# A change to a kernel

A Trainium2 kernel in Tile for eight cores. Each change is traced through the code before it is run; then its result is given, and at the end why.

## The inputs

From the reference program:

~~~python
kernel_name = 'mk_prb_d1_jaxref_r8_3da866'
~~~

The reference program's inputs, by name, type and shape, before any split over the cores:

~~~text
L0_attn_x: bfloat16 [16, 256, 128]
L0_attn_in_proj_w: bfloat16 [4, 384, 128]
L0_attn_in_proj_b: bfloat16 [4, 384]
L0_attn_out_proj_w: bfloat16 [4, 128, 128]
L0_attn_out_proj_b: bfloat16 [4, 128]
L0_attn_ffn1_w: bfloat16 [4, 512, 128]
L0_attn_ffn1_b: bfloat16 [4, 512]
L0_attn_ffn2_w: bfloat16 [4, 128, 512]
L0_attn_ffn2_b: bfloat16 [4, 128]
L0_attn_ln1_w: bfloat16 [4, 128]
L0_attn_ln1_b: bfloat16 [4, 128]
L0_attn_ln2_w: bfloat16 [4, 128]
L0_attn_ln2_b: bfloat16 [4, 128]
L0_attn_final_w: bfloat16 [128]
L0_attn_final_b: bfloat16 [128]
L0_ffn_router_prob: bfloat16 [4, 256, 4]
L0_ffn_norm_w: bfloat16 [128]
L0_ffn_norm_b: bfloat16 [128]
L0_ffn_q_w: bfloat16 [128, 128]
L0_ffn_q_b: bfloat16 [128]
L0_ffn_k_w: bfloat16 [128, 128]
L0_ffn_k_b: bfloat16 [128]
L0_ffn_v_w: bfloat16 [128, 128]
L0_ffn_v_b: bfloat16 [128]
L0_ffn_o_w: bfloat16 [128, 128]
L0_ffn_o_b: bfloat16 [128]
~~~

## The kernel

This version passes the check below. Lines that stand in the diff are not repeated here, as marked.

~~~python
import numpy as np
import ml_dtypes
from concourse import mybir
from concourse.mybir import ActivationFunctionType as AF
from concourse.mybir import AluOpType as ALU
BF = mybir.dt.bfloat16
F32 = mybir.dt.float32
AX = mybir.AxisListType.X
L, D, H, T, NB = 4, 128, 16, 256, 2
EPS = 1e-5
BIG = 1.0e30
def input_shard_spec():
    return {"L0_attn_x": (("core_a", "core_b", "hbm"), None, None)}
def _bf(a):
    return np.asarray(a, np.float32).astype(ml_dtypes.bfloat16)
def _constants():
    c = {}
    p = np.arange(128)
    c["ident"] = np.eye(128)
    km = np.zeros((128, 4, 256))
    for j in range(4):
        km[(p // 8) % 4 == j, j, :] = 1.0
    c["kmask"] = km
    sl = np.zeros((128, 128))
# ... lines 25 to 35 stand in the diff
            hi = _bf(v).astype(np.float64)
            mid = _bf(v - hi).astype(np.float64)
            lo = _bf(v - hi - mid).astype(np.float64)
            for r, part in enumerate((hi, mid, lo)):
                sr[32 * g + r, j] = part
                lc[32 * g + 4 + r, j] = part
            lc[32 * g + j, j] = 1.0
        for j in range(2):
            lcf[32 * g + j, j] = 1.0
    ml = np.zeros((128, 4, 128))
    mlt = np.zeros((128, 4, 128))
    idr = np.zeros((128, 4, 32))
    n = np.arange(128)
    for l in range(32):
        idr[p % 32 == l, :, l] = 1.0
# ... lines 51 to 57 stand in the diff
        a2 = a.reshape(128, -1)
        out[n] = (off, a.shape[1:])
        off += a2.shape[1]
        parts.append(_bf(a2))
    return np.ascontiguousarray(np.concatenate(parts, 1)), out
def kernel(tc, ins, outs):
    nc = tc.nc
    I = {k[3:]: v[tuple(slice(None) for _ in v.shape)] for k, v in ins.items()}
    out = outs[0][:, :, :]
    V, S, G, P, SY = nc.vector, nc.scalar, nc.gpsimd, nc.tensor, nc.sync
    carr, cofs = _constants()
    ctab = nc.inline_tensor(carr, name="ctab")
    c32 = np.zeros((128, 130), np.float32)
    c32[:, :128] = np.eye(128)
    for j in range(2):
# ... lines 73 to 98 stand in the diff
            if len(shp) == 2:
                v = v.rearrange("p (a b) -> p a b", a=shp[0])
            return v
# ... lines 102 to 399 stand in the diff
                    for kb in range(2):
                        P.matmul(pov[:, qb, h, :], pf[kb][:, h, 128 * qb:128 * qb + 128], vaf[2 * b + kb][:, h, :], start=(kb == 0), stop=(kb == 1))
            rc = sm.tile([128, 2, 8, 1], F32, tag="rcf", name="rcf")
# ... lines 403 to 415 stand in the diff
                m = 128 >> e
# ... lines 417 to 444 stand in the diff
~~~

## The check

Each version is built for the chip and then run in the instruction-level simulator with its race detector on. The run must end, and the outputs must be finite and agree with the reference within bounds. A version can fail by a data race, a semaphore race, a deadlock, NaN or inf, wrong values, a read of memory that it has not written, or a refusal by the build. The simulator fills memory that was never written with NaN and refuses most reads of bytes that still belong to an earlier tile. Tile gives a tile its slot at its first write; tiles of one tag take their slots in the order in which the code first writes them, while other ready work may be reordered; a deadlock over slots is found when the kernel is built.

## Change 1, to the kernel above

~~~diff
--- before.py
+++ after.py
@@ -25,11 +25,9 @@
     sr = np.zeros((128, 4, 256))
     lc = np.zeros((128, 4, 256))
     lcf = np.zeros((128, 2, 128))
-    m4 = np.zeros((128, 128))
     k = np.arange(256)
     for g in range(4):
         sl[32 * g:32 * g + 3] = 1.0
-        m4[:, 32 * g + 4:32 * g + 7] = 1.0
         for j in range(4):
             slope = np.float64(2.0 ** (-0.5 * (4 * g + j + 1)))
             v = (np.float32(slope) * k).astype(np.float64)
@@ -51,7 +49,7 @@
         for cc in range(4):
             ml[p % 32 == l, cc, :] = np.where(n < 32 * cc + l, -BIG, 0.0)
             mlt[p % 32 == l, cc, :] = np.where(n > 32 * cc + l, -BIG, 0.0)
-    c.update(sl=sl, sr=sr, lc=lc, lcf=lcf, m4=m4, ml=ml, mlt=mlt, idr=idr)
+    c.update(sl=sl, sr=sr, lc=lc, lcf=lcf, ml=ml, mlt=mlt, idr=idr)
     out, off = {}, 0
     parts = []
     for n, a in c.items():
@@ -73,26 +71,80 @@
         c32[(np.arange(128) // 16) % 2 == j, 128 + j] = 1.0
     ctab32 = nc.inline_tensor(c32, name="ctab32")
     from contextlib import ExitStack
+    import heapq
     with ExitStack() as es:
         con = es.enter_context(tc.sbuf_pool(name="con", bufs=1))
         wk = es.enter_context(tc.sbuf_pool(name="wk", bufs=2))
-        sm = es.enter_context(tc.sbuf_pool(name="sm", bufs=4))
-        pb = es.enter_context(tc.sbuf_pool(name="pb", bufs=2))
+        sm = es.enter_context(tc.sbuf_pool(name="sm", bufs=3))
+        pb = es.enter_context(tc.sbuf_pool(name="pb", bufs=1))
         ps = es.enter_context(tc.psum_pool(name="ps", bufs=3))
         pt_ = es.enter_context(tc.psum_pool(name="pt", bufs=3))
-        pm = es.enter_context(tc.psum_pool(name="pm", bufs=2))
+        pm = es.enter_context(tc.psum_pool(name="pm", bufs=1))
         def stile():
             return ps.tile([128, 512], F32, tag="s", name="s")
-        def ttile():
-            return pt_.tile([128, 512], F32, tag="t", name="t")
-        def mis(dt=F32):
-            return pm.tile([128, 512 if dt == F32 else 1024], dt, tag="mis", name="mis")
+        def ttile(dt=F32):
+            return pt_.tile([128, 512 if dt == F32 else 1024], dt, tag="t", name="t")
+        def mis(b, dt=F32):
+            return pm.tile([128, 512 if dt == F32 else 1024], dt, tag=f"mis{b}", name="mis")
         xin = con.tile([128, 4, 128], BF, name="xin")
+        ct = con.tile([128, carr.shape[1]], BF, name="ct")
+        vrow = con.tile([128, 128], BF, name="vrow")
+        wnat = [con.tile([128, 12, 128], BF, name=f"wnat{l}") for l in range(L)]
+        wfn = con.tile([128, 4, 128], BF, name="wfn")
+        ct32 = con.tile([128, 130], F32, name="ct32")
+        bc = con.tile([128, 12, 128], BF, name="bc")
+        nA = cofs["sl"][0]
+        V.memset(vrow[:], 0.0)
+        rows, n = {}, 0
+        vec = []
+        for nm, ap in (
+            ("ln1w", I["attn_ln1_w"]), ("ln1b", I["attn_ln1_b"]),
+            ("bi", I["attn_in_proj_b"].rearrange("l (c d) -> (l c) d", d=128)),
+            ("nw", I["ffn_norm_w"].rearrange("(o d) -> o d", o=1)),
+            ("nb", I["ffn_norm_b"].rearrange("(o d) -> o d", o=1)),
+            ("qb", I["ffn_q_b"].rearrange("(o d) -> o d", o=1)),
+            ("ln2w", I["attn_ln2_w"]), ("ln2b", I["attn_ln2_b"]),
+            ("b1", I["attn_ffn1_b"].rearrange("l (c d) -> (l c) d", d=128)),
+        ):
+            rows[nm] = n
+            vec.append((n, ap))
+            n += ap.shape[0]
+        def vload(eng, i):
+            r, ap = vec[i]
+            eng.dma_start(out=vrow[r:r + ap.shape[0], :], in_=ap)
+        def wload(eng, l, part):
+            w = wnat[l]
+            if part == 0:
+                eng.dma_start(out=w[:, 0:3, :], in_=I["attn_in_proj_w"][l].rearrange("(c o) d -> o c d", o=128))
+            elif part == 1:
+                eng.dma_start(out=w[:, 3, :], in_=I["attn_out_proj_w"][l])
+            elif part == 2:
+                eng.dma_start(out=w[:, 4:8, :], in_=I["attn_ffn1_w"][l].rearrange("(c o) d -> o c d", o=128))
+            else:
+                eng.dma_start(out=w[:, 8:12, :], in_=I["attn_ffn2_w"][l].rearrange("o (c d) -> o c d", d=128))
         SY.dma_start(out=xin[:], in_=I["attn_x"].rearrange("b (q p) d -> p (b q) d", p=128))
-        ct = con.tile([128, carr.shape[1]], BF, name="ct")
-        S.dma_start(out=ct[:], in_=ctab[:])
-        ct32 = con.tile([128, 130], F32, name="ct32")
-        S.dma_start(out=ct32[:], in_=ctab32[:])
+        S.dma_start(out=ct[:, 0:nA], in_=ctab[:, 0:nA])
+        wload(SY, 0, 0)
+        vload(S, 0)
+        vload(S, 1)
+        vload(S, 2)
+        for i in range(3, 9):
+            vload(G, i)
+        SY.dma_start(out=wfn[:, 0, :], in_=I["ffn_q_w"])
+        SY.dma_start(out=wfn[:, 1, :], in_=I["ffn_k_w"])
+        S.dma_start(out=ct[:, nA:], in_=ctab[:, nA:])
+        G.dma_start(out=ct32[:], in_=ctab32[:])
+        SY.dma_start(out=wfn[:, 2, :], in_=I["ffn_v_w"])
+        SY.dma_start(out=wfn[:, 3, :], in_=I["ffn_o_w"])
+        for part in (1, 2, 3):
+            wload(SY, 0, part)
+        for i, nm in ((8, "ffn_v_b"), (9, "ffn_o_b"), (10, "attn_final_w"), (11, "attn_final_b")):
+            G.dma_start(out=bc[:, i, :], in_=I[nm].rearrange("(o d) -> o d", o=1).broadcast_to([128, 128]))
+        G.dma_start(out=bc[:, 0:4, :], in_=I["attn_out_proj_b"].unsqueeze(0).broadcast_to([128, 4, 128]))
+        G.dma_start(out=bc[:, 4:8, :], in_=I["attn_ffn2_b"].unsqueeze(0).broadcast_to([128, 4, 128]))
+        for l in range(1, L):
+            for part in range(4):
+                wload(SY, l, part)
         def C(n):
             o, shp = cofs[n]
             v = ct[:, o:o + int(np.prod(shp))]
@@ -102,298 +154,289 @@
         ident = C("ident")
         nhalf = con.tile([128, 4], F32, name="nhalf")
         V.memset(nhalf[:], -0.5)
-        rows = {}
-        vrow = con.tile([128, 128], BF, name="vrow")
-        V.memset(vrow[:], 0.0)
-        n = 0
-        for nm, ap in (
-            ("bi", I["attn_in_proj_b"].rearrange("l (c d) -> (l c) d", d=128)),
-            ("b1", I["attn_ffn1_b"].rearrange("l (c d) -> (l c) d", d=128)),
-            ("ln1w", I["attn_ln1_w"]), ("ln1b", I["attn_ln1_b"]),
-            ("ln2w", I["attn_ln2_w"]), ("ln2b", I["attn_ln2_b"]),
-            ("nw", I["ffn_norm_w"].rearrange("(o d) -> o d", o=1)),
-            ("nb", I["ffn_norm_b"].rearrange("(o d) -> o d", o=1)),
-            ("qb", I["ffn_q_b"].rearrange("(o d) -> o d", o=1)),
-            ("kb", I["ffn_k_b"].rearrange("(o d) -> o d", o=1)),
-        ):
-            r = ap.shape[0]
-            SY.dma_start(out=vrow[n:n + r, :], in_=ap)
-            rows[nm] = n
-            n += r
-        vps = mis(BF)
-        P.transpose(vps[:, :128], vrow[:], ident)
+        m4 = [con.tile([128, 128], BF, name=f"m4_{i}") for i in range(4)]
+        m4f = [con.tile([128, 128], BF, name=f"m4f_{i}") for i in range(4)]
+        va = [con.tile([128, 16, 9], BF, name=f"va{i}") for i in range(4)]
+        vaf = [con.tile([128, 8, 17], BF, name=f"vaf{i}") for i in range(4)]
+        xfT = con.tile([128, 2, 256], F32, name="xfT")
+        oTf = [con.tile([128, 256], BF, name=f"oTf{b}") for b in range(NB)]
+        for i in range(4):
+            V.memset(m4[i][:], 0.0)
+            V.memset(m4[i][:].rearrange("p (g c) -> p g c", g=4)[:, :, 4:7], 1.0)
+            V.memset(va[i][:], 1.0)
+        for i in range(4):
+            V.memset(m4f[i][:], 0.0)
+            V.memset(vaf[i][:], 1.0)
+        V.memset(xfT[:], 0.0)
+        for b in range(NB):
+            V.memset(oTf[b][:], 0.0)
         vcol = con.tile([128, 128], F32, name="vcol")
-        V.tensor_copy(vcol[:], vps[:, :128])
         def col(nm, i=0):
             return vcol[:, rows[nm] + i:rows[nm] + i + 1]
         qs8 = float(8 ** -0.5)
         bqs = con.tile([128, 4], F32, name="bqs")
-        for l in range(L):
-            V.tensor_scalar(bqs[:, l:l + 1], col("bi", 3 * l), qs8, None, ALU.mult)
-        bc = con.tile([128, 16, 128], BF, name="bc")
-        G.dma_start(out=bc[:, 0:4, :], in_=I["attn_in_proj_b"][:, 256:384].unsqueeze(0).broadcast_to([128, 4, 128]))
-        G.dma_start(out=bc[:, 4:8, :], in_=I["attn_out_proj_b"].unsqueeze(0).broadcast_to([128, 4, 128]))
-        G.dma_start(out=bc[:, 8:12, :], in_=I["attn_ffn2_b"].unsqueeze(0).broadcast_to([128, 4, 128]))
-        for i, nm in enumerate(("ffn_v_b", "ffn_o_b", "attn_final_w", "attn_final_b")):
-            G.dma_start(out=bc[:, 12 + i, :], in_=I[nm].rearrange("(o d) -> o d", o=1).broadcast_to([128, 128]))
-        wnat = []
-        for l in range(L):
-            w = con.tile([128, 12, 128], BF, name=f"wnat{l}")
-            SY.dma_start(out=w[:, 0:3, :], in_=I["attn_in_proj_w"][l].rearrange("(c o) d -> o c d", o=128))
-            SY.dma_start(out=w[:, 3, :], in_=I["attn_out_proj_w"][l])
-            SY.dma_start(out=w[:, 4:8, :], in_=I["attn_ffn1_w"][l].rearrange("(c o) d -> o c d", o=128))
-            SY.dma_start(out=w[:, 8:12, :], in_=I["attn_ffn2_w"][l].rearrange("o (c d) -> o c d", d=128))
-            wnat.append(w)
-        wfn = con.tile([128, 4, 128], BF, name="wfn")
-        for i, nm in enumerate(("q", "k", "v", "o")):
-            SY.dma_start(out=wfn[:, i, :], in_=I[f"ffn_{nm}_w"])
-        wT = []
-        def prep_weights(l):
+        bcx = con.tile([128, 4, 128], F32, name="bcx")
+        wT = {}
+        def vec_setup():
+            vps = ttile(BF)
+            P.transpose(vps[:, :128], vrow[:], ident)
+            V.tensor_copy(vcol[:], vps[:, :128])
+            for l in range(L):
+                V.tensor_scalar(bqs[:, l:l + 1], col("bi", 3 * l), qs8, None, ALU.mult)
+        def prep_qkv(l):
             t = con.tile([128, 12, 128], BF, name=f"wT{l}")
+            wT[l] = t
             tv = t[:].rearrange("p a b -> p (a b)")
-            for c0 in (0, 6):
-                pt = mis(BF)
-                for c in range(6):
-                    P.transpose(pt[:, c * 128:(c + 1) * 128], wnat[l][:, c0 + c, :], ident)
-                S.copy(tv[:, c0 * 128:(c0 + 6) * 128], pt[:, 0:768])
-            wT.append(t)
-        m4 = [con.tile([128, 128], BF, name=f"m4_{i}") for i in range(4)]
-        m4f = [con.tile([128, 128], BF, name=f"m4f_{i}") for i in range(4)]
-        va = [con.tile([128, 16, 9], BF, name=f"va{i}") for i in range(4)]
-        vaf = [con.tile([128, 8, 17], BF, name=f"vaf{i}") for i in range(4)]
-        for i in range(4):
-            G.tensor_copy(m4[i][:], C("m4"))
-            G.memset(m4f[i][:], 0.0)
-            G.memset(va[i][:], 1.0)
-            G.memset(vaf[i][:], 1.0)
-        def stats(src, nb):
-            st = sm.tile([128, nb, 6], F32, tag=f"st{nb}", name="st")
-            mv = sm.tile([128, nb, 2], F32, tag=f"mv{nb}", name="mv")
-            rs = sm.tile([128, nb], F32, tag=f"rs{nb}", name="rs")
-            for i in range(nb):
+            pt = ttile(BF)
+            for c in range(3):
+                P.transpose(pt[:, c * 128:(c + 1) * 128], wnat[l][:, c, :], ident)
+            S.copy(tv[:, 0:384], pt[:, 0:384])
+        def prep_rest(l):
+            t = wT[l]
+            tv = t[:].rearrange("p a b -> p (a b)")
+            pt = ttile(BF)
+            for c in range(3, 8):
+                P.transpose(pt[:, (c - 3) * 128:(c - 2) * 128], wnat[l][:, c, :], ident)
+            V.tensor_copy(tv[:, 384:1024], pt[:, 0:640])
+            pt = ttile(BF)
+            for c in range(8, 12):
+                P.transpose(pt[:, (c - 8) * 128:(c - 7) * 128], wnat[l][:, c, :], ident)
+            S.copy(tv[:, 1024:1536], pt[:, 0:512])
+            bvb = wk.tile([128, 128], BF, tag="bvb", name="bvb")
+            G.tensor_copy(bvb[:], col("bi", 3 * l + 2).broadcast_to([128, 128]))
+            pt = ttile()
+            P.matmul(pt[:, 0:128], bvb[:], t[:, 3, :], start=True, stop=True)
+            V.tensor_tensor(bcx[:, l, :], pt[:, 0:128], bc[:, l, :], ALU.add)
+        def stats(src, b):
+            st = sm.tile([128, 2, 6], F32, tag=f"st{b}", name="st")
+            mv = sm.tile([128, 2, 2], F32, tag=f"mv{b}", name="mv")
+            rs = sm.tile([128, 2], F32, tag=f"rs{b}", name="rs")
+            for i in range(2):
                 V.bn_stats(st[:, i, :], src[:, i, :])
-            for i in range(nb):
+            for i in range(2):
                 V.bn_aggr(mv[:, i, :], st[:, i, :])
-            V.tensor_scalar(rs[:], mv[:, :, 1], EPS, None, ALU.add)
-            G.tensor_tensor(rs[:], rs[:], nhalf[:, 0:nb], ALU.pow)
+            G.tensor_scalar(rs[:], mv[:, :, 1], EPS, None, ALU.add)
+            G.tensor_tensor(rs[:], rs[:], nhalf[:, 0:2], ALU.pow)
             return mv, rs
+        def norm_T(src, b, wcol, bcol, tag):
+            mv, rs = stats(src, b)
+            nmr = sm.tile([128, 2], F32, tag=f"nmr{b}", name="nmr")
+            V.tensor_scalar(nmr[:], mv[:, :, 0], -1.0, None, ALU.mult)
+            G.tensor_tensor(nmr[:], nmr[:], rs[:], ALU.mult)
+            xh = wk.tile([128, 2, 128], BF, tag=f"xh{b}", name="xh")
+            G.tensor_scalar(xh[:, 0, :], src[:, 0, :], rs[:, 0:1], nmr[:, 0:1], ALU.mult, ALU.add)
+            S.activation(xh[:, 1, :], src[:, 1, :], AF.Identity, bias=nmr[:, 1:2], scale=rs[:, 1:2])
+            pt = mis(b, BF)
+            for i in (1, 0):
+                P.transpose(pt[:, i * 128:(i + 1) * 128], xh[:, i, :], ident)
+            xT = wk.tile([128, 256], BF, tag=f"xT{b}", name="xT")
+            V.tensor_scalar(xT[:], pt[:, 0:256], wcol, bcol, ALU.mult, ALU.add)
+            return xT
         x = [con.tile([128, 2, 128], F32, name=f"x{b}") for b in range(NB)]
         base = [con.tile([128, 2, 128], F32, name=f"base{b}") for b in range(NB)]
-        xnf = [con.tile([128, 2, 128], F32, name=f"xnf{b}") for b in range(NB)]
-        for b in range(NB):
+        def input_norm(b):
             xi = xin[:, 2 * b:2 * b + 2, :]
-            mv, rs = stats(xi, 2)
+            mv, rs = stats(xi, b)
             for i in range(2):
                 V.tensor_scalar(x[b][:, i, :], xi[:, i, :], mv[:, i, 0:1], rs[:, i:i + 1], ALU.subtract, ALU.mult)
-        def layer(l):
+        def RG(g):
+            return slice(32 * g, 32 * g + 32)
+        def skew(tiles, dt):
+            n_ = len(tiles)
+            for i in range(n_ + 2):
+                for st in range(3):
+                    if 0 <= i - st < n_:
+                        tiles[i - st][st]()
+                yield dt
+        def layer(b, l):
             W = wT[l]
-            for b in range(NB):
-                mv, rs = stats(x[b], 2)
-                xh = wk.tile([128, 2, 128], BF, tag="xh", name="xh")
-                for i in range(2):
-                    G.tensor_scalar(xh[:, i, :], x[b][:, i, :], mv[:, i, 0:1], rs[:, i:i + 1], ALU.subtract, ALU.mult)
-                xb = wk.tile([128, 2, 128], F32, tag="xb", name="xb")
-                G.tensor_tensor(xb[:], x[b][:], bc[:, 4 + l, :].unsqueeze(1).broadcast_to([128, 2, 128]), ALU.add)
-                pt = mis(BF)
-                for i in range(2):
-                    P.transpose(pt[:, i * 128:(i + 1) * 128], xh[:, i, :], ident)
-                xT = wk.tile([128, 256], BF, tag="xT", name="xT")
-                V.tensor_scalar(xT[:], pt[:, 0:256], col("ln1w", l), col("ln1b", l), ALU.mult, ALU.add)
-                pq = mis()
-                P.matmul(pq[:, 0:256], W[:, 0, :], xT[:], start=True, stop=True)
-                P.matmul(pq[:, 256:512], W[:, 1, :], xT[:], start=True, stop=True)
-                kT = wk.tile([128, 256], BF, tag="kT", name="kT")
-                S.activation(kT[:], pq[:, 256:512], AF.Identity, bias=col("bi", 3 * l + 1))
-                qT = wk.tile([128, 256], BF, tag="qT", name="qT")
-                S.activation(qT[:], pq[:, 0:256], AF.Identity, bias=bqs[:, l:l + 1], scale=qs8)
-                kx = wk.tile([128, 4, 256], BF, tag="kx", name="kx")
-                V.tensor_tensor(kx[:], kT[:].unsqueeze(1).broadcast_to([128, 4, 256]), C("kmask"), ALU.mult)
-                pv = mis()
-                for i in range(2):
-                    P.matmul(pv[:, i * 128:(i + 1) * 128], xT[:, i * 128:(i + 1) * 128], W[:, 2, :], start=True, stop=True)
-                for i in range(2):
-                    V.tensor_tensor(
-                        va[2 * b + i][:, :, 0:8],
-                        pv[:, i * 128:(i + 1) * 128].rearrange("p (h d) -> p h d", h=16),
-                        bc[:, l, :].rearrange("p (h d) -> p h d", h=16), ALU.add)
-                sl, sr, lc, ml, mlt, idr = (C(n_) for n_ in ("sl", "sr", "lc", "ml", "mlt", "idr"))
-                def RG(g):
-                    return slice(32 * g, 32 * g + 32)
-                steps = []
-                def s_tile(qb, g, jj):
-                    r = RG(g)
-                    nj = 4 if qb == 0 else 2
-                    js = slice(nj * jj, nj * jj + nj)
-                    kw = 128 * (qb + 1)
-                    st_ = {}
-                    def main():
-                        st_["t"] = stile()
-                        o = st_["o"] = st_["t"][:].rearrange("p (j k) -> p j k", j=nj)
-                        P.matmul(o, qT[r, 128 * qb:128 * qb + 128], kx[r, js, 0:kw], start=True, stop=False, skip_group_check=True)
-                    def aux():
-                        P.matmul(st_["o"], sl[r, :], sr[r, js, 0:kw], start=False, stop=True, skip_group_check=True)
-                    def mask():
-                        for c in range(4):
-                            P.matmul(st_["o"][:, :, kw - 128 + 32 * c:kw - 96 + 32 * c], ml[r, c, :], idr[r, 0:nj, :], start=False, stop=True, skip_group_check=True)
-                        V.tensor_reduce(m4[2 * b + qb][:, 32 * g + nj * jj:32 * g + nj * jj + nj], st_["o"], AX, ALU.max, negate=True)
-                    return main, aux, mask
-                def t_tile(kb, g, jj):
-                    r = RG(g)
-                    nj = 2 if kb == 0 else 4
-                    q0 = 128 * kb
-                    qw = 256 - q0
-                    st_ = {}
-                    def main():
-                        st_["t"] = ttile()
-                        st_["o"] = st_["t"][:].rearrange("p (j q) -> p j q", j=nj)
-                        for j in range(nj):
-                            P.matmul(st_["o"][:, j, :], kx[r, nj * jj + j, q0:q0 + 128], qT[r, q0:256], start=(j == 0), stop=False, skip_group_check=True)
-                    def aux():
-                        for j in range(nj):
-                            P.matmul(st_["o"][:, j, :], lc[r, nj * jj + j, q0:q0 + 128], R[r, q0:256], start=False, stop=True, skip_group_check=True)
-                    def mask():
-                        for c in range(4):
-                            P.matmul(st_["o"][:, :, 32 * c:32 * c + 32], mlt[r, c, :], idr[r, 0:nj, :], start=False, stop=True, skip_group_check=True)
-                        pk = p0 if kb == 0 else p1
-                        S.activation(pk[:, 4 * g + nj * jj:4 * g + nj * jj + nj, :], st_["o"], AF.Exp)
-                    return main, aux, mask
-                def run(tiles):
-                    n_ = len(tiles)
-                    for i in range(n_ + 2):
-                        for st in range(3):
-                            if 0 <= i - st < n_:
-                                tiles[i - st][st]()
-                run([s_tile(0, g, 0) for g in range(4)] + [s_tile(1, g, jj) for jj in range(2) for g in range(4)])
-                pr = mis(BF)
-                for i in range(2):
-                    P.transpose(pr[:, i * 128:(i + 1) * 128], m4[2 * b + i][:], ident)
-                R = wk.tile([128, 256], BF, tag="R", name="R")
-                V.tensor_copy(R[:], pr[:, 0:256])
-                p0 = pb.tile([128, 16, 256], BF, tag="p0", name="p0")
-                p1 = pb.tile([128, 16, 128], BF, tag="p1", name="p1")
-                run([t_tile(0, g, jj) for jj in range(2) for g in range(4)] + [t_tile(1, g, 0) for g in range(4)])
-                po = mis()
-                pov = po[:, 0:288].rearrange("p (q h d) -> p q h d", q=2, h=16)
-                for h in range(16):
-                    P.matmul(pov[:, 0, h, :], p0[:, h, 0:128], va[2 * b][:, h, :], start=True, stop=True)
-                for h in range(16):
-                    P.matmul(pov[:, 1, h, :], p0[:, h, 128:256], va[2 * b][:, h, :], start=True, stop=False)
-                    P.matmul(pov[:, 1, h, :], p1[:, h, :], va[2 * b + 1][:, h, :], start=False, stop=True)
-                rc = sm.tile([128, 2, 16, 1], F32, tag="rc", name="rc")
-                V.reciprocal(rc[:], pov[:, :, :, 8:9])
-                on = wk.tile([128, 2, 16, 8], BF, tag="on", name="on")
-                V.tensor_tensor(on[:], pov[:, :, :, 0:8], rc[:].broadcast_to([128, 2, 16, 8]), ALU.mult)
-                pt = mis(BF)
-                for i in range(2):
-                    P.transpose(pt[:, i * 128:(i + 1) * 128], on[:, i, :, :].rearrange("p h d -> p (h d)"), ident)
-                oT = wk.tile([128, 256], BF, tag="oT", name="oT")
-                S.copy(oT[:], pt[:, 0:256])
-                pa = mis()
-                for i in range(2):
-                    P.matmul(pa[:, i * 128:(i + 1) * 128], oT[:, i * 128:(i + 1) * 128], W[:, 3, :], start=True, stop=True)
-                V.tensor_tensor(x[b][:], pa[:, 0:256].rearrange("p (a d) -> p a d", a=2), xb[:], ALU.add)
-            for b in range(NB):
-                mv, rs = stats(x[b], 2)
-                xh = wk.tile([128, 2, 128], BF, tag="xh", name="xh2")
-                for i in range(2):
-                    G.tensor_scalar(xh[:, i, :], x[b][:, i, :], mv[:, i, 0:1], rs[:, i:i + 1], ALU.subtract, ALU.mult)
-                xb = wk.tile([128, 2, 128], F32, tag="xb", name="xb2")
-                G.tensor_tensor(xb[:], x[b][:], bc[:, 8 + l, :].unsqueeze(1).broadcast_to([128, 2, 128]), ALU.add)
-                pt = mis(BF)
-                for i in range(2):
-                    P.transpose(pt[:, i * 128:(i + 1) * 128], xh[:, i, :], ident)
-                xT = wk.tile([128, 256], BF, tag="xT", name="xT2")
-                V.tensor_scalar(xT[:], pt[:, 0:256], col("ln2w", l), col("ln2b", l), ALU.mult, ALU.add)
-                hT = wk.tile([128, 4, 256], BF, tag="hT", name="hT")
+            xT = norm_T(x[b], b, col("ln1w", l), col("ln1b", l), "xT")
+            yield 2.2
+            xb = wk.tile([128, 2, 128], F32, tag=f"xb{b}", name="xb")
+            pq = mis(b)
+            P.matmul(pq[:, 256:512], W[:, 1, :], xT[:], start=True, stop=True)
+            P.matmul(pq[:, 0:256], W[:, 0, :], xT[:], start=True, stop=True)
+            kT = wk.tile([128, 256], BF, tag=f"kT{b}", name="kT")
+            S.copy(kT[:], pq[:, 256:512])
+            qT = wk.tile([128, 256], BF, tag=f"qT{b}", name="qT")
+            S.activation(qT[:], pq[:, 0:256], AF.Identity, bias=bqs[:, l:l + 1], scale=qs8)
+            kx = wk.tile([128, 4, 256], BF, tag=f"kx{b}", name="kx")
+            V.tensor_tensor(kx[:], kT[:].unsqueeze(1).broadcast_to([128, 4, 256]), C("kmask"), ALU.mult)
+            yield 1.8
+            sl, sr, lc, ml, mlt, idr = (C(n_) for n_ in ("sl", "sr", "lc", "ml", "mlt", "idr"))
+            def s_tile(qb, g, jj):
+                r = RG(g)
+                nj = 4 if qb == 0 else 2
+                js = slice(nj * jj, nj * jj + nj)
+                kw = 128 * (qb + 1)
+                st_ = {}
+                def main():
+                    st_["t"] = stile()
+                    o = st_["o"] = st_["t"][:].rearrange("p (j k) -> p j k", j=nj)
+                    P.matmul(o, qT[r, 128 * qb:128 * qb + 128], kx[r, js, 0:kw], start=True, stop=False, skip_group_check=True)
+                def aux():
+                    P.matmul(st_["o"], sl[r, :], sr[r, js, 0:kw], start=False, stop=True, skip_group_check=True)
+                def mask():
+                    for c in range(4):
+                        P.matmul(st_["o"][:, :, kw - 128 + 32 * c:kw - 96 + 32 * c], ml[r, c, :], idr[r, 0:nj, :], start=False, stop=True, skip_group_check=True)
+                    V.tensor_reduce(m4[2 * b + qb][:, 32 * g + nj * jj:32 * g + nj * jj + nj], st_["o"], AX, ALU.max, negate=True)
+                return main, aux, mask
+            def t_tile(kb, g, jj):
+                r = RG(g)
+                nj = 2 if kb == 0 else 4
+                q0 = 128 * kb
+                st_ = {}
+                def main():
+                    st_["t"] = ttile()
+                    st_["o"] = st_["t"][:].rearrange("p (j q) -> p j q", j=nj)
+                    for j in range(nj):
+                        P.matmul(st_["o"][:, j, :], kx[r, nj * jj + j, q0:q0 + 128], qT[r, q0:256], start=(j == 0), stop=False, skip_group_check=True)
+                def aux():
+                    for j in range(nj):
+                        P.matmul(st_["o"][:, j, :], lc[r, nj * jj + j, q0:q0 + 128], R[r, q0:256], start=False, stop=True, skip_group_check=True)
+                def mask():
+                    for c in range(4):
+                        P.matmul(st_["o"][:, :, 32 * c:32 * c + 32], mlt[r, c, :], idr[r, 0:nj, :], start=False, stop=True, skip_group_check=True)
+                    pk = p0 if kb == 0 else p1
+                    S.activation(pk[:, 4 * g + nj * jj:4 * g + nj * jj + nj, :], st_["o"], AF.Exp)
+                return main, aux, mask
+            st_ = [s_tile(0, g, 0) for g in range(4)] + [s_tile(1, g, jj) for jj in range(2) for g in range(4)]
+            for k_, dt in enumerate(skew(st_, 0.62)):
+                if k_ == 4:
+                    pv = mis(b)
+                    for i in range(2):
+                        P.matmul(pv[:, i * 128:(i + 1) * 128], xT[:, i * 128:(i + 1) * 128], W[:, 2, :], start=True, stop=True)
+                    for i in range(2):
+                        S.copy(va[2 * b + i][:, :, 0:8], pv[:, i * 128:(i + 1) * 128].rearrange("p (h d) -> p h d", h=16))
+                yield dt
+            G.tensor_tensor(xb[:], x[b][:], bcx[:, l, :].unsqueeze(1).broadcast_to([128, 2, 128]), ALU.add)
+            pr = mis(b, BF)
+            for i in range(2):
+                P.transpose(pr[:, i * 128:(i + 1) * 128], m4[2 * b + i][:], ident)
+            R = wk.tile([128, 256], BF, tag=f"R{b}", name="R")
+            V.tensor_copy(R[:], pr[:, 0:256])
+            yield 0.8
+            p0 = pb.tile([128, 16, 256], BF, tag=f"p0{b}", name="p0")
+            p1 = pb.tile([128, 16, 128], BF, tag=f"p1{b}", name="p1")
+            yield from skew([t_tile(0, g, jj) for jj in range(2) for g in range(4)] + [t_tile(1, g, 0) for g in range(4)], 0.55)
+            po = mis(b)
+            pov = po[:, 0:288].rearrange("p (q h d) -> p q h d", q=2, h=16)
+            for h in range(16):
+                P.matmul(pov[:, 0, h, :], p0[:, h, 0:128], va[2 * b][:, h, :], start=True, stop=True)
+            for h in range(16):
+                P.matmul(pov[:, 1, h, :], p0[:, h, 128:256], va[2 * b][:, h, :], start=True, stop=False)
+                P.matmul(pov[:, 1, h, :], p1[:, h, :], va[2 * b + 1][:, h, :], start=False, stop=True)
+            rc = sm.tile([128, 2, 16, 1], F32, tag=f"rc{b}", name="rc")
+            V.reciprocal(rc[:], pov[:, :, :, 8:9])
+            on = wk.tile([128, 2, 16, 8], BF, tag=f"on{b}", name="on")
+            V.tensor_tensor(on[:], pov[:, :, :, 0:8], rc[:].broadcast_to([128, 2, 16, 8]), ALU.mult)
+            yield 1.3
+            pt = mis(b, BF)
+            for i in range(2):
+                P.transpose(pt[:, i * 128:(i + 1) * 128], on[:, i, :, :].rearrange("p h d -> p (h d)"), ident)
+            oT = wk.tile([128, 256], BF, tag=f"oT{b}", name="oT")
+            S.copy(oT[:], pt[:, 0:256])
+            pa = mis(b)
+            for i in range(2):
+                P.matmul(pa[:, i * 128:(i + 1) * 128], oT[:, i * 128:(i + 1) * 128], W[:, 3, :], start=True, stop=True)
+            V.tensor_tensor(x[b][:], pa[:, 0:256].rearrange("p (a d) -> p a d", a=2), xb[:], ALU.add)
+            yield 1.5
+            xT2 = norm_T(x[b], b, col("ln2w", l), col("ln2b", l), "xT2")
+            xb2 = wk.tile([128, 2, 128], F32, tag=f"xb{b}", name="xb2")
+            G.tensor_tensor(xb2[:], x[b][:], bc[:, 4 + l, :].unsqueeze(1).broadcast_to([128, 2, 128]), ALU.add)
+            yield 2.2
+            hT = wk.tile([128, 4, 256], BF, tag=f"hT{b}", name="hT")
+            for c in range(4):
+                if c % 2 == 0:
+                    ph = ttile()
+                pc = ph[:, (c % 2) * 256:(c % 2) * 256 + 256]
+                P.matmul(pc, W[:, 4 + c, :], xT2[:], start=True, stop=True)
+                S.activation(hT[:, c, :], pc, AF.Gelu, bias=col("b1", 4 * l + c))
+            yield 1.8
+            py = mis(b)
+            for i in range(2):
                 for c in range(4):
-                    if c % 2 == 0:
-                        ph = ttile()
-                    pc = ph[:, (c % 2) * 256:(c % 2) * 256 + 256]
-                    P.matmul(pc, W[:, 4 + c, :], xT[:], start=True, stop=True)
-                    S.activation(hT[:, c, :], pc, AF.Gelu, bias=col("b1", 4 * l + c))
-                py = mis()
-                for i in range(2):
-                    for c in range(4):
-                        P.matmul(py[:, i * 128:(i + 1) * 128], hT[:, c, i * 128:(i + 1) * 128], W[:, 8 + c, :], start=(c == 0), stop=(c == 3))
-                V.tensor_tensor(x[b][:], py[:, 0:256].rearrange("p (a d) -> p a d", a=2), xb[:], ALU.add)
+                    P.matmul(py[:, i * 128:(i + 1) * 128], hT[:, c, i * 128:(i + 1) * 128], W[:, 8 + c, :], start=(c == 0), stop=(c == 3))
+            V.tensor_tensor(x[b][:], py[:, 0:256].rearrange("p (a d) -> p a d", a=2), xb2[:], ALU.add)
+            yield 1.0
+        wfT = con.tile([128, 2, 128], BF, name="wfT")
         wfT32 = con.tile([128, 2, 128], F32, name="wfT32")
-        wfT = con.tile([128, 2, 128], BF, name="wfT")
-        xfT = con.tile([128, 2, 256], F32, name="xfT")
-        oTf = [con.tile([128, 256], BF, name=f"oTf{b}") for b in range(NB)]
         qf = con.tile([128, 512], F32, name="qf")
         kxf = con.tile([128, 2, 512], F32, name="kxf")
-        xfb = con.tile([128, 512], BF, name="xfb")
-        def f_setup():
-            pt = mis(BF)
+        xfb = con.tile([128, 2, 256], BF, name="xfb")
+        xnf = [con.tile([128, 2, 128], F32, name=f"xnf{b}") for b in range(NB)]
+        def f_weights():
+            pt = ttile(BF)
             for c in range(4):
                 P.transpose(pt[:, c * 128:(c + 1) * 128], wfn[:, c, :], ident)
-            V.tensor_copy(wfT32[:], pt[:, 0:256].rearrange("p (a b) -> p a b", a=2))
-            V.tensor_copy(wfT[:], pt[:, 256:512].rearrange("p (a b) -> p a b", a=2))
-            G.memset(xfT[:], 0.0)
-            for b in range(NB):
-                G.memset(oTf[b][:], 0.0)
-            px = mis()
-            for b in range(NB):
-                mv, rs = stats(x[b], 2)
-                for i in range(2):
-                    G.tensor_scalar(xnf[b][:, i, :], x[b][:, i, :], mv[:, i, 0:1], rs[:, i:i + 1], ALU.subtract, ALU.mult)
-                G.tensor_tensor(base[b][:], x[b][:], xin[:, 2 * b:2 * b + 2, :], ALU.add)
-                G.tensor_tensor(base[b][:], base[b][:], bc[:, 15, :].unsqueeze(1).broadcast_to([128, 2, 128]), ALU.add)
-                for e in range(4):
-                    m = 128 >> e
-                    pp = slice(64 * (e % 2), 64 * (e % 2) + 64)
-                    V.tensor_tensor(base[b][pp, e // 2, 0:m], base[b][pp, e // 2, 0:m], bc[pp, 13, 0:m], ALU.add)
-                for i in range(2):
-                    P.transpose(px[:, (2 * b + i) * 128:(2 * b + i + 1) * 128], xnf[b][:, i, :], ct32[:, 0:128])
-            pxv = px[:].rearrange("p (b t) -> p b t", b=2)
+            V.tensor_copy(wfT32[:].rearrange("p a b -> p (a b)"), pt[:, 0:256])
+            V.tensor_copy(wfT[:].rearrange("p a b -> p (a b)"), pt[:, 256:512])
+        def f_norm(b):
+            mv, rs = stats(x[b], b)
+            for i in range(2):
+                V.tensor_scalar(xnf[b][:, i, :], x[b][:, i, :], mv[:, i, 0:1], rs[:, i:i + 1], ALU.subtract, ALU.mult)
+            G.tensor_tensor(base[b][:], x[b][:], xin[:, 2 * b:2 * b + 2, :], ALU.add)
+            G.tensor_tensor(base[b][:], base[b][:], bc[:, 11, :].unsqueeze(1).broadcast_to([128, 2, 128]), ALU.add)
+            for e in range(4):
+                m = 128 >> e
+                pp = slice(64 * (e % 2), 64 * (e % 2) + 64)
+                G.tensor_tensor(base[b][pp, e // 2, 0:m], base[b][pp, e // 2, 0:m], bc[pp, 9, 0:m], ALU.add)
+        def f_branch(b):
+            t0 = 256 * b
+            lcf = C("lcf")
+            px = ttile()
+            for i in range(2):
+                P.transpose(px[:, i * 128:(i + 1) * 128], xnf[b][:, i, :], ct32[:, 0:128])
             for e in range(4):
                 m = 128 >> e
                 ts_ = slice(64 * e, 64 * e + 64)
-                V.tensor_scalar(xfT[0:m, :, ts_], pxv[0:m, :, ts_], col("nw")[0:m, :], col("nb")[0:m, :], ALU.mult, ALU.add)
-            xf2 = xfT[:].rearrange("p b t -> p (b t)")
-            V.tensor_copy(xfb[:], xf2)
-            pq = mis()
-            P.matmul(pq[:], wfT32[:, 0, :], xf2, start=True, stop=True)
-            V.tensor_scalar(qf[:], pq[:], col("qb"), float(128 ** -0.5), ALU.add, ALU.mult)
-            pk = mis()
-            P.matmul(pk[:], wfT32[:, 1, :], xf2, start=True, stop=True)
+                V.tensor_scalar(xfT[0:m, b, ts_], px[0:m, ts_], col("nw")[0:m, :], col("nb")[0:m, :], ALU.mult, ALU.add)
+            S.copy(xfb[:, b, :], xfT[:, b, :])
+            yield 1.2
+            pq = ttile()
+            P.matmul(pq[:, 0:256], wfT32[:, 0, :], xfT[:, b, :], start=True, stop=True)
+            P.matmul(pq[:, 256:512], wfT32[:, 1, :], xfT[:, b, :], start=True, stop=True)
+            V.tensor_scalar(qf[:, t0:t0 + 256], pq[:, 0:256], col("qb"), float(128 ** -0.5), ALU.add, ALU.mult)
             for j in range(2):
-                V.tensor_scalar(kxf[:, j, :], pk[:], col("kb"), ct32[:, 128 + j:129 + j], ALU.add, ALU.mult)
-            pv = mis()
-            for i in range(4):
-                P.matmul(pv[:, i * 128:(i + 1) * 128], xfb[:, i * 128:(i + 1) * 128], wfT[:, 0, :], start=True, stop=True)
-            for i in range(4):
+                S.activation(kxf[:, j, t0:t0 + 256], pq[:, 256:512], AF.Copy, scale=ct32[:, 128 + j:129 + j])
+            pv = ttile()
+            for i in range(2):
+                P.matmul(pv[:, i * 128:(i + 1) * 128], xfb[:, b, i * 128:(i + 1) * 128], wfT[:, 0, :], start=True, stop=True)
+            for i in range(2):
                 V.tensor_tensor(
-                    vaf[i][:, :, 0:16], pv[:, i * 128:(i + 1) * 128].rearrange("p (h d) -> p h d", h=8),
-                    bc[:, 12, :].rearrange("p (h d) -> p h d", h=8), ALU.add)
-        def f_attn(b):
-            lcf = C("lcf")
-            t0 = 256 * b
+                    vaf[2 * b + i][:, :, 0:16], pv[:, i * 128:(i + 1) * 128].rearrange("p (h d) -> p h d", h=8),
+                    bc[:, 8, :].rearrange("p (h d) -> p h d", h=8), ALU.add)
+            yield 1.5
             for qb in range(2):
                 for g in range(4):
                     t = stile()
-                    r = slice(32 * g, 32 * g + 32)
+                    r = RG(g)
                     o = t[:].rearrange("p (j k) -> p j k", j=2)
                     P.matmul(o, qf[r, t0 + 128 * qb:t0 + 128 * qb + 128], kxf[r, :, t0:t0 + 256], start=True, stop=True)
                     V.tensor_reduce(m4f[2 * b + qb][:, 32 * g:32 * g + 2], o, AX, ALU.max, negate=True)
-            pr = mis(BF)
+                    yield 0.6
+            pr = ttile(BF)
             for i in range(2):
                 P.transpose(pr[:, i * 128:(i + 1) * 128], m4f[2 * b + i][:], ident)
             R = wk.tile([128, 256], BF, tag="Rf", name="Rf")
             V.tensor_copy(R[:], pr[:, 0:256])
+            yield 0.8
             pf = []
             for kb in range(2):
                 pk = pb.tile([128, 8, 256], BF, tag=f"pf{kb}", name="pf")
                 pf.append(pk)
                 for g in range(4):
                     t = ttile()
-                    r = slice(32 * g, 32 * g + 32)
+                    r = RG(g)
                     for j in range(2):
                         o = t[:, j * 256:j * 256 + 256]
                         P.matmul(o, kxf[r, j, t0 + 128 * kb:t0 + 128 * kb + 128], qf[r, t0:t0 + 256], start=(j == 0), stop=False, skip_group_check=True)
+                    for j in range(2):
+                        o = t[:, j * 256:j * 256 + 256]
                         P.matmul(o, lcf[r, j, :], R[r, :], start=False, stop=True, skip_group_check=True)
                     S.activation(pk[:, 2 * g:2 * g + 2, :], t[:].rearrange("p (j k) -> p j k", j=2), AF.Exp)
-            po = mis()
+                    yield 0.55
+            po = ttile()
             pov = po[:, 0:272].rearrange("p (q h d) -> p q h d", q=2, h=8)
             for qb in range(2):
                 for h in range(8):
@@ -403,13 +446,14 @@
             V.reciprocal(rc[:], pov[:, :, :, 16:17])
             on = wk.tile([128, 2, 8, 16], BF, tag="onf", name="onf")
             V.tensor_tensor(on[:], pov[:, :, :, 0:16], rc[:].broadcast_to([128, 2, 8, 16]), ALU.mult)
-            pt = mis(BF)
+            yield 1.3
+            pt = ttile(BF)
             for i in range(2):
                 P.transpose(pt[:, i * 128:(i + 1) * 128], on[:, i, :, :].rearrange("p h d -> p (h d)"), ident)
             for e in range(4):
                 m = 128 >> e
                 V.tensor_copy(oTf[b][0:m, 64 * e:64 * e + 64], pt[0:m, 64 * e:64 * e + 64])
-            pa = mis()
+            pa = ttile()
             for i in range(2):
                 P.matmul(pa[:, i * 128:(i + 1) * 128], oTf[b][:, i * 128:(i + 1) * 128], wfT[:, 1, :], start=True, stop=True)
             for e in range(4):
@@ -417,28 +461,66 @@
                 pp = slice(64 * (e % 2), 64 * (e % 2) + 64)
                 o = (e // 2) * 128
                 V.tensor_tensor(base[b][pp, e // 2, 0:m], pa[pp, o:o + m], base[b][pp, e // 2, 0:m], ALU.add)
-        prep_weights(0)
-        f_setup()
-        layer(0)
-        for l in range(1, L):
-            prep_weights(l)
-            if l <= 2:
-                f_attn(l - 1)
-            layer(l)
-        mine = con.tile([128, 4, 128], BF, name="mine")
-        for b in range(NB):
-            mv, rs = stats(x[b], 2)
-            xh = wk.tile([128, 2, 128], F32, tag="xfin", name="xfin")
-            for i in range(2):
-                V.tensor_scalar(xh[:, i, :], x[b][:, i, :], mv[:, i, 0:1], rs[:, i:i + 1], ALU.subtract, ALU.mult)
-            V.tensor_tensor(xh[:], xh[:], bc[:, 14, :].unsqueeze(1).broadcast_to([128, 2, 128]), ALU.mult)
-            V.tensor_tensor(mine[:, 2 * b:2 * b + 2, :], xh[:], base[b][:], ALU.add)
-        every = con.tile([128, 8, 512], BF, name="every")
-        with tc.collective(replica_groups=[list(range(8))], shared_outs=[every[:]], sems=1) as cc:
-            (recv,) = cc.sems
-            inc = cc.remote_dma_broadcast_einops(every[:], mine[:].rearrange("p a d -> p (a d)"), remote_sem=recv, repeat="R p f -> S p R f")
-            cc.wait_inc(recv, inc, acquire=[every[:]])
-        ov = out.rearrange("(r b) (q p) d -> p r (b q) d", r=8, p=128)
-        ev = every[:].rearrange("p r (k d) -> p r k d", d=128)
-        SY.dma_start(out=ov[:, 0:4], in_=ev[:, 0:4])
-        S.dma_start(out=ov[:, 4:8], in_=ev[:, 4:8])
+            yield 1.5
+        every = [con.tile([128, 8, 256], BF, name=f"every{b}") for b in range(NB)]
+        ov = out.rearrange("(r b) (q p) d -> b p r q d", r=8, p=128)
+        def finish(b):
+            mv, rs = stats(x[b], b)
+            mine = con.tile([128, 2, 128], BF, name=f"mine{b}")
+            xc = wk.tile([128, 2, 128], F32, tag="xfin", name="xfin")
+            for i in range(2):
+                V.scalar_tensor_tensor(xc[:, i, :], x[b][:, i, :], mv[:, i, 0:1], bc[:, 10, :], ALU.subtract, ALU.mult)
+            for i in range(2):
+                V.scalar_tensor_tensor(mine[:, i, :], xc[:, i, :], rs[:, i:i + 1], base[b][:, i, :], ALU.mult, ALU.add)
+            with tc.collective(replica_groups=[list(range(8))], shared_outs=[every[b][:]], sems=1) as cc:
+                (recv,) = cc.sems
+                inc = cc.remote_dma_broadcast_einops(every[b][:], mine[:].rearrange("p a d -> p (a d)"), remote_sem=recv, repeat="R p f -> S p R f")
+                cc.wait_inc(recv, inc, acquire=[every[b][:]])
+            ev = every[b][:].rearrange("p r (k d) -> p r k d", d=128)
+            SY.dma_start(out=ov[b, :, :, 0], in_=ev[:, :, 0])
+            S.dma_start(out=ov[b, :, :, 1], in_=ev[:, :, 1])
+            yield 8
+        def stream0():
+            input_norm(0)
+            yield 1.5
+            prep_qkv(0)
+            vec_setup()
+            yield 1.0
+            for l in range(L):
+                k_ = 0
+                for dt in layer(0, l):
+                    k_ += 1
+                    if l == 0 and k_ == 8:
+                        prep_rest(0)
+                    if l + 1 < L and k_ == 18:
+                        prep_qkv(l + 1)
+                    if l + 1 < L and k_ == 22:
+                        prep_rest(l + 1)
+                    yield dt
+            yield from finish(0)
+        def stream1():
+            yield 1.0
+            input_norm(1)
+            yield 1.5
+            f_weights()
+            yield 1.0
+            f_norm(1)
+            yield 2.0
+            yield from f_branch(1)
+            for l in range(L):
+                yield from layer(1, l)
+            yield from finish(1)
+        def stream2():
+            yield 2.6
+            f_norm(0)
+            yield 30.0
+            for dt in f_branch(0):
+                yield dt * 2.5
+        heap = [(0.0, i, s) for i, s in enumerate((stream0(), stream1(), stream2()))]
+        heapq.heapify(heap)
+        while heap:
+            t, i, s = heapq.heappop(heap)
+            try:
+                heapq.heappush(heap, (t + next(s), i, s))
+            except StopIteration:
+                pass
~~~

### Trace

1. The hunks in order.
 - Constants: `m4` leaves the table, so `ct` shrinks.
 - Pools: `sm` 4 to 3, `pb` 2 to 1, `pm` 2 to 1 with tags `mis0` and `mis1`; `ttile` takes a dtype.
 - Loads: `ct` in two parts, `vrow` rows reordered without `kb`, `bc` 16 to 12 rows, weights spread over queues.
 - Setup: V memsets, `vec_setup`, `prep_qkv`, `prep_rest`, new `bcx` and `bvb`.
 - `stats` and `norm_T`: GpSimd and ScalarE forms.
 - `layer(b, l)` becomes a generator with tags per batch; k and v biases go.
 - `f_setup`/`f_attn` become `f_weights`, `f_norm`, `f_branch`, per batch.
 - `finish(b)`: two collectives, `every0` and `every1`. A heap interleaves three streams.

2. PSUM. `ps` has 3 banks, `pt` 3, and `mis0` plus `mis1` one each: 8 banks. A BF tile of 1024 and an F32 tile of 512 are both 2 KiB. This fits the eight banks exactly.

3. SBUF growth from tags per batch. `ct` is 128+1024+128+1024+1024+256+512+512+128 = 4736 BF elements, 9472 bytes. `con` comes to roughly 75 KB with `every`, `wnat` and `wT`. `pb` is 2·8192 + 2·4096 + 2·4096 = 32768. `wk` is about 8.7 KB × 2 batches × 2 bufs, plus a few KB. The sum is near 150 KB against roughly 208 KB, far from the limit.

4. Setup reads. Does anything read a column of `ct` under a wrong name? `nA = cofs["sl"][0]` is 128+1024 = 1152, because `ident` and `kmask` precede `update(sl=...)`. The two DMAs cover 0:1152 and 1152:4736. `C("m4")` has no remaining user: the memset of 0.0 and the one of 1.0 on columns 4:7 of each group rebuild it.

5. `vrow` rows: 4+4+12+1+1+1+4+4+16 = 47, and the rest is zeroed by `V.memset(vrow[:], 0.0)`, emitted before the DMAs. `rows` is keyed by name, and every `col` name exists; `kb` is no longer asked for. `bc`: 0:4 out-proj, 4:8 ffn2, 8 `ffn_v_b`, 9 `ffn_o_b`, 10 final w, 11 final b. The readers use `bc[:, l, :]`, `bc[:, 4 + l, :]`, 8, 9, 10 and 11, which match.

6. Dropped biases: does the result change? The k bias adds q·bk, one number per query over all keys. The max in `s_tile` and the exponent in `t_tile` both omit it, so softmax is unchanged. The same holds in `f_branch`. The v bias passes through normalized weights: Wo·bv is added by `P.matmul(pt[:, 0:128], bvb[:], t[:, 3, :], ...)`, where `bvb[d, m]` = bv[d] and `t[:, 3, :]` is Wo transposed [d, o]. Every row of the product is Wo·bv, and `bcx` adds `bc[:, l, :]`. The algebra is equal.

7. Python order of the streams, by heap times.
 - t=0: `input_norm(0)`; 1.0: `input_norm(1)`; 1.5: `prep_qkv(0)` and `vec_setup`; 2.5: `layer(0, 0)` starts, and stream 1 runs `f_weights`; 2.6: `f_norm(0)`; 3.5: `f_norm(1)`; 5.5: `f_branch(1)`.
 - `x[0]` is first overwritten after the attention of layer 0, past t=20, so `f_norm(0)` reads the normalized input.
 - `f_branch(1)` takes 1.2+1.5+4.8+0.8+4.4+1.3+1.5 = 15.5 and ends at 21. `f_branch(0)` starts at 32.6, so the `pf0`/`pf1` tiles do not interleave, and it ends near 71.4.

8. Layer yields: 2 + 14 + 1 + 14 + 5 = 36, about 29 time units. `prep_rest(0)` at yield 8 precedes the read of `bcx[:, 0, :]`, which follows the s tiles (yield 16). `prep_qkv(l + 1)` at 18 and `prep_rest(l + 1)` at 22 precede stream 0's next layer. Stream 1 starts layers at 21, 50, 79, 108 against stream 0's 2.5, 31.5, 60.5, 89.5, so `wT[l]` always exists. `finish(0)` at about 118 follows `f_branch(0)`, so `base[0]` is complete.

9. Slots of tag `t`: can they lock? `skew` leaves two tiles open at a yield: tile i with `main`, tile i-1 with `aux`. At the next step `main` of i+1 takes the third slot. If stream 1 or `prep_rest` takes that slot in between, `main` of i+1 must wait, though the mask of i-1 stands after it in the code.
 Does that mask need the blocked tile? It reads `mlt`, `idr`, its own bank, and writes `p0` or `p1`; none depends on tile i+1. Other ready work may be reordered, so mask and Exp run and free the bank. The same holds for two skews together (4 tiles wanted): each open tile finishes with no new `t` tile, since `R` comes from `mis(b)`. Other users open and close their `t` tile inside one yield span. No cycle, provided the scheduler lets the masks past the blocked write.

10. Tag `s`: the same argument. Mask and reduce write `m4`, which needs no `s` tile. The f reads close at once.

11. Tag `mis{b}` with one slot: `pt`, `pq`, `pv`, `pr`, `po`, `pt`, `pa`, `pt`, `py`. Each is written after the previous one's readers in code: `xT` before `pq`; `kT`, `qT` before `pv`; `va` before `pr`; `R` before `po`; `on`, `oT` before `pa`. Only one stream uses each tag. Closed.

12. `p0` with one buffer: the next layer's first Exp waits for the previous `pov` matmuls of the same batch, which are emitted earlier and depend on nothing later.

13. PSUM accumulation in `f_branch`. The two `j` main products come first with `start` only at j=0, then both `lcf` products. The first clears the bank's bits, j=1 overwrites on clear bits, and the later ones add. The Trainium skill (PSUM page) warns that a second open `first_mm` in a bank would lose sums; there is none here. It also warns about row tiles sharing a bank; each tile uses one `r`, and a bank passes to another tile only after its reader.

14. Bank sharing by readers: in `f_branch`, V reads `pq[:, 0:256]` and S reads `pq[:, 256:512]` of one bank. This would collide unguarded, but Tile orders same-bank accesses by two engines within a tensor.

15. Operands. GpSimd's compute touches only SBUF, among others `mv`, `rs`, `nmr`, `xh`, `vcol` in the `bvb` copy, `base`, `bcx`. `S.activation` with AP bias and scale is the affine that the Trainium skill's ScalarE page gives, and `AF.Copy` with an AP scale uses the same field. DVE inputs on partitions 64:128 pair with `pa[pp]` at the same start.

16. `finish`: (x − mean)·w, then ·rs + base, equals the old product. `ov[b, :, :, 0]` and `ev[:, :, 0]` are both [p, r, d]. Could a fast core's second broadcast meet a slow core's first wait? Each collective has its own `every[b]` and asks for its own `sems=1`. Each core sends before it waits, in the same order 0 then 1. How the builder reuses a semaphore is not printed, so nothing shows a fault.

17. Statistics: `G.tensor_scalar(rs[:], mv[:, :, 1], EPS, ...)` then pow; `nmr` = −mean·rs. G writes `xh[:, 0]` and S writes `xh[:, 1]`, both before the transposes. `xfT`, `oTf`, `m4f`, `vaf` are memset before any stream runs.

18. Weighing: the riskiest access is `main` of a `t` tile while two streams hold the three slots. It closes on the mask's independence, `P.matmul(st_["o"][:, :, 32 * c:32 * c + 32], mlt[r, c, :], ...)`, and on ready work passing it. The pair of collectives is second. No failing line was found, so a pass is forecast.

Verdict before the run: it passes the check (chance of passing: 80 in 100).

### Result

The version passed the check.

## Why change 1 passed

A near version read memory that it had not written, or went out of bounds:

~~~text
concourse.bass_interp.WorkerFailure: Worker process crashed during simulation: 1 (exit code 1), 2 (exit code 1), 3 (exit code 1), 4 (exit code 1), 5 (exit code 1), 6 (exit code 1), 7 (exit code 1), 8 (exit code 1)
Worker 1 raised RuntimeError: Attempt to read data for sbuf tensor bcx_211 (id: 38) accessed memory that's uninitialized
(The other workers' errors are in this exception's `raised`, and on stderr.)
~~~

From that version to this one (the hunks that bear on the fault; 8 others are left out):

~~~diff
--- before.py
+++ after.py
@@ -308,6 +309,6 @@
                     for i in range(2):
                         S.copy(va[2 * b + i][:, :, 0:8], pv[:, i * 128:(i + 1) * 128].rearrange("p (h d) -> p h d", h=16))
-                    G.tensor_tensor(xb[:], x[b][:], bcx[:, l, :].unsqueeze(1).broadcast_to([128, 2, 128]), ALU.add)
                 yield dt
+            G.tensor_tensor(xb[:], x[b][:], bcx[:, l, :].unsqueeze(1).broadcast_to([128, 2, 128]), ALU.add)
             pr = mis(b, BF)
             for i in range(2):
~~~

The version holds because every `bcx` row is written, in emission order, before the residual add reads it. The tightest case is layer 0 of `stream0`. `prep_rest(0)` runs there only once the generator has handed back its eighth value: `if l == 0 and k_ == 8`. The only read, `G.tensor_tensor(xb[:], x[b][:], bcx[:, l, :]...)`, stands after the `skew` loop. Two yields precede that loop and it makes fourteen, so the read is emitted after the sixteenth, when `bcx[:, 0, :]` has its writer.

In the near version the same add stood inside `if k_ == 4`. That code runs just before the seventh yield, one before `prep_rest(0)`. No earlier line writes `bcx`, so there was nothing for Tile to order the read after. The message reports an uninitialized read of `bcx_211`. It names the tensor and no instruction, but the add is the tensor's only reader.

The deciding rule comes from the code and the message: a read emitted before its only write gets unwritten memory. Later layers were safe in both places, since `prep_rest(l + 1)` comes at yield 22 of the layer before. Layer 0 of `stream1` starts near 21, long after the write.

The trace in hindsight. The forecast was right. Step 8 decided it: `prep_rest(0)` at yield 8, the `bcx` read after yield 16. It did not note how little room an earlier place inside the loop would leave. Step 1 is wrong on a detail that decides nothing: it says that the weights are spread over queues, but every `wload` and every `wfn` load is issued from `SY`; what is spread over `S` and `G` are the `vrow` rows, the constants and the `bc` rows. Recounted: 36 yields and about 29 units per layer, `f_branch` 15.5 units, 47 rows of `vrow`, 4736 elements of `ct`.

Steps 9 and 10 rested on the scheduler letting masks pass a blocked write. The result shows that no deadlock arose, not that a mask ever had to pass. By the yield times the proviso was not needed: the `t` skews of the two batches never overlap (about 16 to 23 and 34.5 to 41.6 in layer 0, then every 29 units), nor do the `s` skews, so the four tiles of step 9 are never wanted, and every other tile of these tags is closed inside its own span. Step 16 left semaphore reuse open; no race was reported. Step 15 did not test GpSimd ops on `base[b][pp, ...]` that follow ops over all partitions; the order of their cores on a chip is not run.

To carry over. When code is split into interleaved Python generators, count the yields to each read of a shared tile and to the conditional that emits its write. The write must be emitted first, for the first layer as well as for those prepared ahead.
